# A change to a kernel

A Trainium2 kernel in raw Bass. Each change is traced through the code before it is run; then its result is given, and at the end why.

## The inputs

The reference program's inputs, by name, type and shape:

~~~text
x: float32 [2, 512, 128]
ctx_768: float32 [2, 154, 96]
g_xattn: float32 [1]
g_ffn: float32 [1]
L0_xattn_Wq: float32 [128, 128]
L0_xattn_bq: float32 [128]
L0_xattn_Wk: float32 [96, 128]
L0_xattn_bk: float32 [128]
L0_xattn_Wv: float32 [96, 128]
L0_xattn_bv: float32 [128]
L0_xattn_Wo: float32 [128, 128]
L0_xattn_bo: float32 [128]
L0_ffn_gate_w: float32 [128, 8]
L0_ffn_w1: float32 [8, 128, 512]
L0_ffn_b1: float32 [8, 512]
L0_ffn_w2: float32 [8, 512, 128]
L0_ffn_b2: float32 [8, 128]
~~~

## The kernel

This version passes the check below. Parts that the changes do not touch are left out, as marked.

~~~python
from contextlib import ExitStack
import concourse.bass as bass
from concourse import mybir
F32 = mybir.dt.float32
BF16 = mybir.dt.bfloat16
I32 = mybir.dt.int32
ALU = mybir.AluOpType
ACT = mybir.ActivationFunctionType
AX = mybir.AxisListType
P = 128
NB, NQ, C = 2, 512, 128
NK, CK = 154, 96
H, D = 16, 8
T = NB * NQ // P
TB = NQ // P
KL = NK - P
G, J = 4, 4
PR = H // 2
M = G // 2
RB = 3
E, FF = 8, 512
# ... lines 22 to 28 stand in the diff
DV = D + 1
# ... lines 30 to 36 stand in the diff
CLAMP = 1e4
LIMIT = 0.95 * CLAMP / SCALE
GD, GA, GP = 14, 4, 4
# ... lines 40 to 46 stand in the diff
m0.2 m0.3 m0.4 f0 q1 qc1 m0.5 m0.6 v0 m0.7 m0.8 qT1 m0.9 w0.3 m1.0 sh0
m1.1 m1.2 w0.3 s0.0 w0.2 s0.1 s0.2 s0.3 m1.3 x1 s0.4 s0.5 s0.6 s0.7 m1.4 q2
# ... lines 49 to 51 left out
s1.9 s1.10 s1.11 qT3 tu0.1 m2.7 s1.12 m2.8 s1.13 ph1.0 m2.9 s1.14 m3.0 s1.15 pv1.0 oc1.0
# ... lines 53 to 63 stand in the diff
    for word in ORDER.split():
        head, _, n = word.partition(".")
# ... lines 66 to 73 stand in the diff
    def __init__(self, place, before):
        self.place, self.before, self.turn, self.scores_before = place, before, None, None
def fillings(steps):
    last, count, open_, of = [0, 0], 0, None, {}
    held, scored = [0, 0], [None, None]
    def new(score):
        place = min((n for n in range(2) if open_ is None or n != open_[0].place), key=lambda n: held[n])
# ... lines 81 to 103 left out
def program(nc, a, out):
    ctx = ExitStack()
    with ctx:
        def sb(name, shape, dt=F32):
            return ctx.enter_context(nc.sbuf_tensor(name, shape, dt))
        def sem(name):
            return ctx.enter_context(nc.semaphore(name))
# ... lines 111 to 113 left out
        bias = sb("bias_rows", [P, 4, C])
# ... lines 115 to 119 left out
        w1 = sb("w1", [C, E, FF]); w2 = sb("w2", [P, E, FC, C])
        b1r = sb("b1_rows", [E * FC, P]); b2 = sb("b2", [P, E, C])
        zf = sb("zeros_f", [P, P]); zb = sb("zeros_b", [P, P], BF16)
# ... lines 123 to 133 stand in the diff
        cxT = sb("context_T", [CK1, NB * P])
# ... lines 135 to 146 left out
        rcs = sb("sum_reciprocals", [P, U * M * UT * 2 * J])
# ... lines 148 to 168 stand in the diff
        xg = qT[:].rearrange("p r q -> p (r q)").bitcast(F32)[:, 0:NBLK * ROW].rearrange("p (i c) -> p i c", i=NBLK)
        old = qs[:].rearrange("p t r c m -> p (t r c m)").bitcast(F32)
        w1c = old[:, 0:4 * FF].rearrange("p (s f) -> p s f", s=4)
        yo = old[:, 6 * FF:7 * FF].rearrange("p (s f) -> p s f", s=4)
        yb = old[:, 7 * FF:7 * FF + 2 * C].rearrange("p (s f) -> p s f", s=2)
        flat = pt[:].rearrange("p n c q -> p n (c q)")
# ... lines 175 to 181 left out
        gn = sb("numbers", [P, NB * H]); gnc = sb("numbers_count", [P, 1]); others = sb("others", [P, 1], I32)
        ring = [ctx.enter_context(nc.psum_tensor(f"ring{i}", [P, 512], F32)) for i in range(RB)]
        pa = [ctx.enter_context(nc.psum_tensor(f"wide{i}", [P, 1024], F32)) for i in range(2)]
        pv = ctx.enter_context(nc.psum_tensor("pv", [P, 512], F32))
        turned = [pv, ring[2]]
        x_in = [sem(f"x_in{i}") for i in range(NB)]; cx_in = sem("cx_in"); cxL_in = sem("cxL_in"); gates_in = sem("gates_in")
        wq_in = sem("wq_in"); wk_in = sem("wk_in"); wv_in = sem("wv_in"); weights_spread = sem("weights_spread"); weights_zero = sem("weights_zero"); wo_in = sem("wo_in")
        bq_in = sem("bq_in"); bk_in = sem("bk_in"); bo_in = sem("bo_in")
# ... lines 190 to 196 stand in the diff
        std_ready = sem("std_ready"); xl_ready = sem("xl_ready"); xl_scaled = sem("xl_scaled"); xbl_ready = sem("xbl_ready")
        cmean_ready = sem("cmean_ready")
# ... lines 199 to 203 left out
        ring_full = sem("ring_full"); ring_free = sem("ring_free")
        half_full = sem("half_full"); half_free = sem("half_free"); wide_full = sem("wide_full"); wide_free = sem("wide_free"); pv_full = sem("pv_full"); oT_ready = sem("oT_ready")
# ... lines 206 to 214 stand in the diff
        b1_ready = sem("b1_ready"); gathered = [sem(f"gathered{i}") for i in range(NBLK)]
        xgT_ps = sem("xgT_ps"); xgT_ready = sem("xgT_ready"); w1c_ready = sem("w1c_ready"); b1c_ready = sem("b1c_ready")
        h_ps = sem("h_ps"); hidden_ready = sem("hidden_ready")
        y_ps = sem("y_ps"); yb_ready = sem("yb_ready"); yo_ready = sem("yo_ready")
# ... lines 219 to 228 stand in the diff
            if s[0] == "score" and fills[s][0][1] == 3:
                exps[fills[s][0][0]] = len(exps)
        turn_of = {n: w.turn for w, n in exps.items()}
        at_ring = {s: n for n, s in enumerate(ringed)}
        freed = [sum(x[0] not in ("out", "kLT") for x in ringed[:n + 1]) for n in range(len(ringed))]
# ... lines 234 to 250 left out
        def _(sp):
# ... lines 252 to 270 left out
            for h in range(2):
                es = slice(h * E // 2, (h + 1) * E // 2)
# ... lines 273 to 291 stand in the diff
                landed(i)
# ... lines 293 to 298 left out
        def _(act):
# ... lines 300 to 303 left out
            act.wait_ge(zeros, 1)
# ... lines 305 to 316 stand in the diff
                kind, u, n = s
# ... lines 318 to 417 left out
                elif kind == "fold1":
                    nc.scalar.activation(wo[:, C:], bank[:, 0:E], ACT.Copy).then_inc(folded, 1)
                    nc.scalar.activation(bog[:], bank[:, E:2 * E], ACT.Copy).then_inc(folded, 1)
                    nc.scalar.activation(xl[:, 0:TB, :].rearrange("p t e -> p (t e)"), bank[:, 2 * E:2 * E + TB * E], ACT.Copy
# ... lines 422 to 427 stand in the diff
                        act.wait_ge(ring_full, at_ring[("turn", (pvs - 2) // M, (pvs - 2) % M)] + 1)
                    nc.scalar.activation(oT[:, pvs % 2, :], pv[:, 0:UQ], ACT.Copy).then_inc(oT_ready, 1)
# ... lines 430 to 436 left out
            with act.If(act.value_load(odd[0:1, 0:1], min_val=0, max_val=P * P) > 0):
# ... lines 438 to 445 left out
                        nc.scalar.activation(gpT[0:KL, NQ:], pa[1][0:KL, NQ:], ACT.Copy).then_inc(gp_act, 1)
# ... lines 447 to 452 stand in the diff
            def copy_turned(i):
                act.wait_ge(xgT_ps, i + 1)
# ... lines 455 to 489 left out
        def _(pool):
# ... lines 491 to 588 left out
            nc.gpsimd.iota(ip_i[:], [[0, 1]], base=0, channel_multiplier=1).then_inc(iotas, 1)
            nc.gpsimd.memset(ones[:], 1.0).then_inc(iotas, 1)
# ... lines 591 to 617 stand in the diff
            pool.wait_ge(std_ready, 1)
            nc.gpsimd.tensor_tensor(xl[:, 0:TB, :], xl[:, 0:TB, :], std[:, 0:TB].unsqueeze(2).to_broadcast([P, TB, E]),
# ... lines 620 to 622 left out
            for u in range(U):
                ts = slice(UT * u, UT * u + UT)
                if u >= TB // UT:
# ... lines 626 to 671 stand in the diff
                    for i in range(a_, min(a_ + 2, NBLK)):
                        scatter(i)
        @block.vector
        def _(dve):
            chain = {"sem": dv, "count": 0}
            def link(ins):
                chain["count"] += 1
                ins.then_inc(chain["sem"], 1)
                dve.wait_ge(chain["sem"], chain["count"])
# ... lines 681 to 697 left out
            for b in range(NB):
                for part in range(2):
                    at = STK + H * part
                    o = ks[:, b * PR:(b + 1) * PR].rearrange("p r a m -> p (r a m)")[:, at:at + (P + 1) * (H - 1) + 1:P + 1]
                    nc.vector.memset(o, 1.0).then_inc(ks_ready[b], 1)
            nc.vector.memset(cxT[CK:CK1, :], 1.0).then_inc(ctx_ones, 1)
            dve.wait_ge(cleared_cx, 1)
# ... lines 705 to 758 stand in the diff
                    ex[i] = nc.vector.value_load(be[0:1, i:i + 1], min_val=0, max_val=E - 1)
            def weights(i):
                if i >= 4:
                    dve.wait_ge(h_ps, FC * (i - 3))
                src = w1[:].rearrange("d e f -> d (e f)")[:, bass.ds(ex[i] * FF, FF)]
# ... lines 764 to 767 left out
            def step(s):
                kind, u, n = s
                if kind == "first":
# ... lines 771 to 775 left out
                    weights(u)
# ... lines 777 to 793 stand in the diff
                    nc.vector.tensor_copy(qT[STK:P, 2:, uq], qT[STK:P, 0:1, uq].to_broadcast([P - STK, PR - 2, UQ])
# ... lines 795 to 898 left out
                elif kind == "out":
                    dve.wait_ge(ring_full, r + 1)
# ... lines 901 to 918 stand in the diff
                elif kind == "stat":
                    dve.wait_ge(x2_ready, U * n + u + 1)
                    for t in range(UT * u, UT * u + UT):
                        last = nc.vector.bn_stats(st2[:, t, :], x2[:, t, :])
                    link(last)
# ... lines 924 to 933 stand in the diff
            dve.wait_ge(ring_free, odd_known)
            is_odd = dve.value_load(odd[0:1, 0:1], min_val=0, max_val=P * P)
            with dve.If(is_odd > 0):
                chain["sem"], chain["count"], before = gp_link, 0, chain["count"]
# ... lines 938 to 974 left out
                with dve.If(dve.value_load(others[0:1, 0:1], min_val=0, max_val=P * NB * H * TB * NK) > 0):
                    for t in range(T):
                        nc.vector.tensor_copy(xn[:, t, :], ring[0][:, (t // TB) * C:(t // TB) * C + C]).then_inc(gp_out, 1)
# ... lines 978 to 993 stand in the diff
                dve.wait_ge(gathered[i], 16)
                if i >= 2:
                    dve.wait_ge(yo_ready, i - 1)
                if i < AT_ONCE:
                    dve.wait_ge(b2c_ready, AT_ONCE)
                    src = b2c[:, i, :]
# ... lines 1000 to 1013 stand in the diff
                weights(i + AT_ONCE)
# ... lines 1015 to 1017 left out
            used = blocks_used(dve)
# ... lines 1019 to 1049 left out
        def _(pe):
            def stay_warm(where, n):
                for _ in range(n):
                    nc.tensor.matmul(where[:, 0:512], zb[:], zb[:].unsqueeze(1).to_broadcast([P, 4, P]), start=True, stop=True)
# ... lines 1054 to 1065 stand in the diff
                    r = at_ring[s]
                    bank = ring[r % RB]
                    if r >= RB:
                        before = ringed[r - RB]
# ... lines 1070 to 1251 left out
                elif kind == "back":
                    if n == 0:
                        pe.wait_ge(ring_free, freed[at_ring[("turn", u, M - 1)]])
                    for t in range(UT):
# ... lines 1256 to 1261 stand in the diff
                elif kind == "out":
                    pe.wait_ge(ring_free, freed[at_ring[("back", u, n)]])
                    pe.wait_ge(wo_in, 16)
                    pe.wait_ge(folded, 2)
                    for t in range(UT):
# ... lines 1267 to 1301 stand in the diff
            is_odd = pe.value_load(odd[0:1, 0:1], min_val=0, max_val=P * P)
            with pe.If(is_odd > 0):
# ... lines 1304 to 1348 left out
                last.then_inc(gp_mean, 1)
# ... lines 1350 to 1369 stand in the diff
                if i >= 2:
# ... lines 1371 to 1441 left out
~~~

## The check

Each version is built for the chip and then run in the instruction-level simulator with its race detector on. The run must end, and the outputs must be finite and agree with the reference within bounds. A version can fail by a data race, a semaphore race, a deadlock, NaN or inf, wrong values, a read of memory that it has not written, or a refusal by the build. The simulator fills memory that was never written with NaN and refuses most reads of bytes that still belong to an earlier tile.

## Change 1, to the kernel above

~~~diff
--- before.py
+++ after.py
@@ -22,7 +22,9 @@
 FC = FF // P
 NBLK = T + E - 1
 CE = C + E
-ROW = 2 * C + E
+ROW = 2 + 2 * C
+ROOM = T * P
+NOWHERE = 2 * T * P
 NPT = 6
 STK = 96
 NC = 6
@@ -30,7 +32,6 @@
 CK1 = CK + 1
 U, UT = 4, 2
 UQ = UT * P
-AHEAD = 8
 AT_ONCE = 3
 CH = (J + 1) * G
 SCALE = float(D) ** -0.5
@@ -40,7 +41,7 @@
 EPS = 1e-5
 NAMES_OF = {"w": "warm", "c": "ctxT", "x": "xT", "k": "k", "l": "k2", "q": "q", "kT": "kT", "qT": "qT", "kL": "kLT", "v": "v",
             "f": "fold0", "lf": "left", "g": "fold1", "m": "max", "sh": "shift", "sp": "spread", "s": "score", "pv": "pv",
-            "tu": "turn", "ba": "back", "ou": "out", "st": "stat", "ro": "route", "no": "norm", "wt": "weight", "er": "early", "rk": "rank", "sl": "slots", "fi": "first", "pl": "places", "la": "lanes", "in": "inverse", "ta": "tally", "ch": "check",
+            "tu": "turn", "ba": "back", "ou": "out", "st": "stat", "ro": "route", "no": "norm", "nx": "normed", "wt": "weight", "er": "early", "fi": "first", "pl": "places", "ta": "tally", "ch": "check",
             "qc": "qcopy", "ph": "pvleft", "oc": "ocopy"}
 ORDER = """
 w0.11 c0 k0 l0 w1.2 x0 q0 qc0 kT0 lf0 w0.8 qT0 kL0 kT1 m0.0 m0.1
@@ -53,11 +54,11 @@
 m3.1 s1.16 sh2 s1.17 m3.2 sp2 s1.18 s1.19 tu1.0 s2.0 s2.1 s2.2 m3.3 s2.3 s2.4 m3.4
 ph1.1 s2.5 s2.6 s2.7 m3.5 s2.8 pv1.1 m3.6 ba0 oc1.1 s2.9 s2.10 s2.11 tu1.1 s2.12 m3.7
 s2.13 s2.14 m3.8 s2.15 ph2.0 m3.9 pv2.0 s2.16 s2.17 s2.18 ba1 sh3 oc2.0 s2.19 sp3 ou0
-s3.0 s3.1 st0 s3.2 s3.3 s3.4 s3.5 ph2.1 s3.6 pv2.1 oc2.1 s3.7 tu2.0 s3.8 s3.9 s3.10
-tu2.1 s3.11 s3.12 s3.13 s3.14 s3.15 ou1 ba2 s3.16 ph3.0 s3.17 pv3.0 s3.18 oc3.0 ro0 st1
-s3.19 ou2 st2 ro1 ph3.1 pv3.1 tu3.0 oc3.1 w1.2 tu3.1 no0 w1.3 ba3 er0 ta3 w1.1
-ou3 st3 ro2 wt0 no1 w1.6 rk0 sl0 wt1 pl0 la0 w2.6 in0 w2.2 ch3 w2.4
-fi0 fi1 fi2
+s3.0 s3.1 st0 s3.2 ou1 s3.3 st1 s3.4 s3.5 ro0 ph2.1 s3.6 pv2.1 oc2.1 s3.7 tu2.0
+s3.8 er0 s3.9 no0 s3.10 tu2.1 s3.11 s3.12 nx0 s3.13 s3.14 wt0 s3.15 ba2 s3.16 ph3.0
+s3.17 pv3.0 s3.18 oc3.0 s3.19 ou2 st2 ro1 ph3.1 pv3.1 tu3.0 oc3.1 w1.2 tu3.1 no1 w1.3
+ba3 er1 wt1 nx1 w1.1 ou3 st3 ro2 no2 w1.6 er2 nx2 wt2 pl0 ta3 w2.6
+w2.2 ch3 w2.4 fi0 fi1 fi2
 """
 def plan():
     steps = []
@@ -66,8 +67,6 @@
         steps.append((NAMES_OF[head[:-1]], int(head[-1]), int(n or 0)))
     return steps
 RT = ((0, TB), (TB, T - UT), (T - UT, T))
-TE = T - UT
-NT = ((0, TE), (TE, T))
 WIDE = ("ctxT", "xT", "v", "fold0", "fold1", "kT", "qT", "shift")
 RING = ("k", "k2", "q", "kLT", "max", "turn", "back", "check", "out")
 class Wide:
@@ -123,11 +122,11 @@
         idf = sb("ident_f", [P, P]); idb = sb("ident_b", [P, P], BF16)
         lmask = sb("left_mask", [P, J])
         mhalf = sb("minus_half", [P, T]); warm = sb("warm", [P, 2])
-        iota_i = sb("iota_i", [P, P], I32); io = sb("iota", [P, P]); iob = sb("iota_b", [P, P], BF16)
+        iota_i = sb("iota_i", [P, P], I32); io = sb("iota", [P, P])
         ip_i = sb("iota_p_i", [P, 1], I32); ip = sb("iota_p", [P, 1])
         one8 = sb("ones8", [P, E]); earlier = sb("earlier", [P, E])
         hi128 = sb("multiples_of_128", [P, NBLK + 1])
-        tri = sb("before", [P, P], BF16); ones = sb("ones", [P, P], BF16)
+        tri = sb("before", [P, P], BF16); ones = sb("ones", [P, P], BF16); share = sb("room_share", [P, E], BF16)
         st = sb("bn_stats", [P, T, 6]); mv = sb("mean_var", [P, T, 2])
         ve = sb("var_eps", [P, T]); rstd = sb("rstd", [P, T])
         xn = sb("x_normed", [P, T, C]); xnT = sb("x_normed_T", [P, T * P])
@@ -148,21 +147,20 @@
         fine = sb("fine", [P, T * H]); finec = sb("fine_count", [P, 1], BF16)
         odd = sb("odd", [P, 1], I32)
         tg = sb("tanh_gates", [P, 2]); xb = sb("x_plus_bias", [P, T, CE])
-        row = sb("row", [P, T, ROW])
-        xn2, x2, logits = row[:, :, 0:C], row[:, :, C:2 * C], row[:, :, 2 * C:2 * C + E]
-        rows = nc.dram_tensor("rows", (T * P, ROW), F32, kind="Internal").ap()
+        row = sb("row", [P, T, ROW + E])
+        xn2, x2, logits = row[:, :, 2:2 + C], row[:, :, 2 + C:ROW], row[:, :, ROW:]
+        rows = nc.dram_tensor("rows", (E * ROOM, ROW), F32, kind="Internal").ap()
         st2 = sb("bn_stats2", [P, T, 6]); mv2 = sb("mean_var2", [P, T, 2])
         rstd2 = sb("rstd2", [P, T])
-        lmax = sb("logit_max", [P, T]); nrstd2 = sb("minus_rstd2", [P, T]); lmin = sb("minus_scaled_max", [P, T]); le = sb("logit_exp", [P, T, E])
+        lmax = sb("logit_max", [P, T]); nrstd2 = sb("minus_rstd2", [P, T]); ld = sb("logit_below_max", [P, T, E]); le = sb("logit_exp", [P, T, E])
         ve2 = sb("var_eps2", [P, T]); ls = sb("exp_sum", [P, T]); lr = sb("exp_sum_recip", [P, T]); shift2 = sb("minus_mean_rstd", [P, T])
         eq = sb("is_max", [P, T, E]); em = sb("best", [P, T]); oh = sb("one_hot", [P, T, E], BF16)
         nbk = sb("blocks_gt", [P, E, T]); nb = sb("blocks", [P, E])
-        base = sb("first_block", [P, E]); end = sb("block_end", [P, E])
-        sl = sb("slot_of_expert", [P, T, E]); slot = sb("slot", [P, T])
-        ge = sb("block_ge", [P, T, NBLK + 1]); hs = sb("block_number", [P, T]); lo = sb("slot_in_block", [P, T])
-        olo = sb("slot_one_hot", [P, T, P], BF16); rhs = sb("block_one_hot", [P, T, 3, NBLK], BF16)
-        tokf = sb("slot_token", [P, NBLK]); gi = sb("gather_index", [P, NBLK], I32)
-        sif = sb("scatter_f", [P, NBLK]); si = sb("scatter_index", [P, NBLK], I32)
+        end = sb("block_end", [P, E]); lack = sb("blocks_lacking", [P, E])
+        sl = sb("slot_of_expert", [P, T, E]); slot = sb("slot", [P, T], I32)
+        si = sb("scatter_index", [P, NBLK], I32)
+        lacks = sb("block_lacks", [P, NBLK, E]); gap = sb("block_gap", [P, NBLK]); startf = sb("block_start_f", [P, NBLK])
+        start = sb("block_start", [P, NBLK], I32)
         bge = sb("block_past", [P, NBLK, E]); bef = sb("block_expert_f", [P, NBLK])
         be = sb("block_expert", [P, NBLK], I32); ub = sb("blocks_used", [P, 1], I32)
         b1 = sb("b1_T", [P, E * FC]); xgT = sb("gathered_T", [P, 2, P]); b1c = sb("b1_of_block", [P, 4, FC]); b2c = sb("b2_of_block", [P, AT_ONCE, C])
@@ -190,7 +188,7 @@
         gw_in = sem("gw_in"); w1_in = sem("w1_in"); w2_in = sem("w2_in"); b1_in = sem("b1_in"); b2_in = sem("b2_in")
         zeros = sem("zeros"); ident = sem("ident"); mask_step = sem("mask_step"); act_warm = sem("act_warm")
         ones_ready = sem("ones_ready"); iotas = sem("iotas"); consts2 = sem("consts2"); gates_ready = sem("gates_ready")
-        cleared_cx = sem("cleared_cx"); cleared_half = sem("cleared_half"); ctx_ones = sem("context_ones"); cleared_ksL = sem("cleared_ksL"); cleared_kLT = sem("cleared_kLT")
+        cleared_cx = sem("cleared_cx"); cleared_half = sem("cleared_half"); filled = sem("filled"); ctx_ones = sem("context_ones"); cleared_ksL = sem("cleared_ksL"); cleared_kLT = sem("cleared_kLT")
         cleared_ks = sem("cleared_ks"); cleared_qs = sem("cleared_qs"); cleared_v = sem("cleared_v")
         cleared_ms = sem("cleared_ms")
         gw_mean = sem("gw_mean"); gwc_ready = sem("gwc_ready"); folded = sem("folded"); bog_ready = sem("bog_ready")
@@ -206,9 +204,9 @@
         shift_ready = sem("shift_ready"); shift_begun = sem("shift_begun"); shift_spread = sem("shift_spread"); tally_ready = sem("tally_ready")
         xb_ready = sem("xb_ready"); x2_ready = sem("x2_ready")
         aggr2 = sem("aggr2"); rstd2_ready = sem("rstd2_ready"); shift2_ready = sem("shift2_ready"); xn2_ready = sem("xn2_ready")
-        lmax_ready = sem("lmax_ready"); nrstd2_ready = sem("nrstd2_ready"); le_ready = sem("le_ready"); weight_ready = sem("weight_ready"); rows_out = sem("rows_out")
-        oh_ready = sem("oh_ready"); rank_ps = sem("rank_ps"); rank_read = sem("rank_read"); olo_ready = sem("olo_ready"); lo_ready = sem("lo_ready"); inv_ps = sem("inv_ps")
-        index_ready = sem("index_ready"); weights_again = sem("weights_again"); b2c_ready = sem("b2c_ready"); expert_ready = sem("expert_ready")
+        ld_ready = sem("ld_ready"); nrstd2_ready = sem("nrstd2_ready"); le_ready = sem("le_ready"); weight_ready = sem("weight_ready"); xn2_last = sem("xn2_last"); placed = sem("placed")
+        oh_ready = sem("oh_ready"); rank_ps = sem("rank_ps"); rank_read = sem("rank_read"); slot_ready = sem("slot_ready"); start_ready = sem("start_ready"); si_ready = sem("si_ready")
+        weights_again = sem("weights_again"); b2c_ready = sem("b2c_ready"); expert_ready = sem("expert_ready")
         gp_dve = sem("general_dve"); gp_pe = sem("general_pe"); gp_act = sem("general_act")
         gp_link = sem("general_link"); gp_mean = sem("general_mean"); gp_out = sem("general_out")
         gp_left = sem("general_left"); gp_left_ready = sem("general_left_ready")
@@ -219,10 +217,9 @@
         scattered = [sem(f"scattered{i}") for i in range(4)]
         steps = plan()
         again = [(kind, u, 1) for u in range(U) for kind in ("back", "out", "stat")]
-        again += [("route", r, 1) for r in range(len(RT))]
-        again += [(kind, r, 1) for r in range(len(NT)) for kind in ("norm", "weight")]
-        again += [(kind, 0, 1) for kind in ("early", "rank", "slots", "places", "lanes", "inverse")]
-        ringed = [s for s in steps + again if s[0] in RING]
+        again += [(kind, r, 1) for r in range(len(RT)) for kind in ("route", "norm", "normed", "weight", "early")]
+        again += [("places", 0, 1)]
+        ringed = [s for s in steps + again if s[0] in RING or s[:2] == ("early", 0)]
         fills = fillings(steps)
         exps = {}
         for s in steps:
@@ -273,19 +270,37 @@
                 sp.dma_start(w1[:, es, :], w1v[:, es, :]).then_inc(w1_in, 16)
                 for e in range(h * E // 2, (h + 1) * E // 2):
                     sp.dma_start(w2[:, e], w2v[:, e]).then_inc(w2_in, 16)
-            rv = rows.rearrange("(t p) c -> p t c", p=P)
-            def rows_of(n):
-                for r, (lo_, hi_) in enumerate(NT):
-                    sp.wait_ge(weight_ready, len(NT) * n + r + 1)
-                    sp.wait_ge(xn2_ready, T * n + hi_)
-                    sp.dma_start(rv[:, lo_:hi_, :], row[:, lo_:hi_, :]).then_inc(rows_out, 16)
-            rows_of(0)
+            flat_rows = rows.rearrange("(p n) c -> p (n c)", p=P).rearrange("p (m z) -> p m z", z=P)
+            parts = E * ROOM * ROW // P // P
+            def fill():
+                for n in range(E):
+                    m = slice(parts * n // E, parts * (n + 1) // E)
+                    sp.dma_start(flat_rows[:, m, :], zf[:].unsqueeze(1).to_broadcast([P, m.stop - m.start, P])).then_inc(filled, 16)
+            def load_blocks(n):
+                sp.wait_ge(start_ready, n + 1)
+                at = {}
+                def address(i):
+                    at[i] = sp.value_load(start[0:1, i:i + 1], min_val=0, max_val=E * ROOM - P)
+                for i in range(4):
+                    address(i)
+                sp.wait_ge(placed, 16 * T * (n + 1))
+                for i in range(NBLK):
+                    sp.dma_start(xg[:, i, :], rows[bass.ds(at[i], P), :]).then_inc(gathered[i], 16)
+                    if i + 4 < NBLK:
+                        address(i + 4)
+            sp.wait_ge(zeros, 1)
+            fill()
+            load_blocks(0)
             sp.wait_ge(ring_free, odd_known)
             with sp.If(sp.value_load(odd[0:1, 0:1], min_val=0, max_val=P * P) > 0):
-                sp.wait_ge(rows_out, 16 * len(NT))
-                rows_of(1)
+                for i in range(NBLK):
+                    sp.wait_ge(gathered[i], 16)
+                fill()
+                load_blocks(1)
                 sp.wait_ge(expert_ready, 4)
             used = blocks_used(sp)
+            for i in range(NBLK):
+                sp.wait_ge(gathered[i], 16)
             def landed(i):
                 sp.wait_ge(scattered[i % 4], 16 * (i // 4 + 1))
             for i in range(T):
@@ -305,12 +320,17 @@
             nc.scalar.activation(warm[:, 0:1], zf[:, 0:1], ACT.Exp).then_inc(act_warm, 1)
             pvs = 0
             def exponentials(s):
-                lo_, hi_ = NT[s[1]]
-                act.wait_ge(shift2_ready, 2 * (len(NT) * s[2] + s[1] + 1))
+                lo_, hi_ = RT[s[1]]
+                act.wait_ge(ld_ready, len(RT) * s[2] + s[1] + 1)
+                act.wait_ge(rstd2_ready, len(RT) * s[2] + s[1] + 1)
                 for t in range(lo_, hi_):
-                    nc.scalar.activation(le[:, t, :], logits[:, t, :], ACT.Exp, bias=lmin[:, t:t + 1], scale=rstd2[:, t:t + 1],
+                    nc.scalar.activation(le[:, t, :], ld[:, t, :], ACT.Exp, scale=rstd2[:, t:t + 1],
                                          accum_out=ls[:, t:t + 1]).then_inc(le_ready, 1)
-                for t in range(lo_, hi_):
+            def normed(s):
+                if s[1] == len(RT) - 1:
+                    return
+                act.wait_ge(shift2_ready, (len(RT) - 1) * s[2] + s[1] + 1)
+                for t in range(*RT[s[1]]):
                     nc.scalar.activation(xn2[:, t, :], x2[:, t, :], ACT.Identity, bias=shift2[:, t:t + 1],
                                          scale=rstd2[:, t:t + 1]).then_inc(xn2_ready, 1)
             for s in steps:
@@ -422,6 +442,8 @@
                                          ).then_inc(wide_free, 1)
                 elif kind == "norm":
                     exponentials(s)
+                elif kind == "normed":
+                    normed(s)
                 elif kind == "ocopy":
                     act.wait_ge(pv_full, pvs + 1)
                     if pvs >= 2:
@@ -447,6 +469,8 @@
                 for s in again:
                     if s[0] == "norm":
                         exponentials(s)
+                    elif s[0] == "normed":
+                        normed(s)
                 act.wait_ge(expert_ready, 4)
                 act.wait_ge(act_warm, 2)
                 nc.scalar.activation(warm[:, 1:2], warm[:, 0:1], ACT.Gelu).then_inc(act_warm, 1)
@@ -591,27 +615,37 @@
             nc.gpsimd.memset(one8[:], 1.0).then_inc(iotas, 1)
             pool.wait_ge(iotas, 4)
             nc.gpsimd.tensor_copy(io[:], iota_i[:]).then_inc(consts2, 1)
-            nc.gpsimd.tensor_copy(iob[:], iota_i[:]).then_inc(consts2, 1)
-            nc.gpsimd.memset(base[:, 0:1], 0.0).then_inc(consts2, 1)
             nc.gpsimd.tensor_copy(ip[:], ip_i[:]).then_inc(consts2, 1)
             nc.gpsimd.affine_select(out=tri[:], in_=ones[:], compare_op=ALU.is_gt, fill=0.0, base=0,
                                     pattern=[[1, P]], channel_multiplier=-1).then_inc(consts2, 1)
-            pool.wait_ge(consts2, 5)
+            pool.wait_ge(consts2, 3)
             nc.gpsimd.tensor_scalar(earlier[:], io[:, 0:E], -0.5 / E, 0.5, ALU.mult, ALU.add).then_inc(consts2, 1)
             nc.gpsimd.tensor_scalar(hi128[:], io[:, 0:NBLK + 1], float(P), None, ALU.mult).then_inc(consts2, 1)
+            nc.gpsimd.tensor_scalar(share[:], io[:, 0:E], float(ROOM // P), None, ALU.mult).then_inc(consts2, 1)
+            pool.wait_ge(consts2, 6)
+            nc.gpsimd.tensor_scalar(row[:, :, 1], hi128[:, 0:T], ip[:], -float(NOWHERE), ALU.add, ALU.add).then_inc(consts2, 1)
             def inverse_std2(r, n):
-                ts = slice(*NT[r])
-                at = len(NT) * n + r
-                pool.wait_ge(aggr2, T * n + NT[r][1])
+                ts = slice(*RT[r])
+                at = len(RT) * n + r
+                pool.wait_ge(aggr2, T * n + RT[r][1])
                 nc.gpsimd.tensor_scalar(ve2[:, ts], mv2[:, ts, 1], EPS, None, ALU.add).then_inc(pl, 1)
                 pool.wait_ge(pl, at + 1)
                 nc.gpsimd.tensor_tensor(rstd2[:, ts], ve2[:, ts], mhalf[:, ts], ALU.pow).then_inc(rstd2_ready, 1)
-                pool.wait_ge(lmax_ready, len(RT) * n + 2 + r)
-                pool.wait_ge(rstd2_ready, at + 1)
-                nc.gpsimd.tensor_scalar(nrstd2[:, ts], rstd2[:, ts], -1.0, None, ALU.mult).then_inc(nrstd2_ready, 1)
-                pool.wait_ge(nrstd2_ready, at + 1)
-                nc.gpsimd.tensor_tensor(lmin[:, ts], lmax[:, ts], nrstd2[:, ts], ALU.mult).then_inc(shift2_ready, 1)
-                nc.gpsimd.tensor_tensor(shift2[:, ts], mv2[:, ts, 0], nrstd2[:, ts], ALU.mult).then_inc(shift2_ready, 1)
+                if r < len(RT) - 1:
+                    pool.wait_ge(rstd2_ready, at + 1)
+                    nc.gpsimd.tensor_scalar(nrstd2[:, ts], rstd2[:, ts], -1.0, None, ALU.mult).then_inc(nrstd2_ready, 1)
+                    pool.wait_ge(nrstd2_ready, (len(RT) - 1) * n + r + 1)
+                    nc.gpsimd.tensor_tensor(shift2[:, ts], mv2[:, ts, 0], nrstd2[:, ts], ALU.mult).then_inc(shift2_ready, 1)
+            def place(t, n):
+                r = next(r for r, (lo_, hi_) in enumerate(RT) if t < hi_)
+                pool.wait_ge(slot_ready, len(RT) * n + r + 1)
+                pool.wait_ge(weight_ready, len(RT) * n + r + 1)
+                if r < len(RT) - 1:
+                    pool.wait_ge(xn2_ready, RT[-1][0] * n + t + 1)
+                else:
+                    pool.wait_ge(xn2_last, UT * n + t - RT[r][0] + 1)
+                nc.gpsimd.indirect_dma_start(rows[:], bass.IndirectOffsetOnAxis(ap=slot[:, t:t + 1], axis=0), row[:, t, 0:ROW],
+                                             None).then_inc(placed, 16)
             pool.wait_ge(wide_free, fills[("fold1", 0, 0)][0].turn)
             pool.wait_ge(gates_ready, 1)
             nc.gpsimd.tensor_scalar(bog[:], bog[:], tg[:, 0:1], None, ALU.mult).then_inc(bog_ready, 1)
@@ -626,46 +660,34 @@
                     pool.wait_ge(xl_ready, u - TB // UT + 1)
                 nc.gpsimd.tensor_tensor(xb[:, ts, C:], xl[:, ts, :], bog[:].unsqueeze(1).to_broadcast([P, UT, E]),
                                         ALU.add).then_inc(xbl_ready, 1)
-            def early_lanes(n, tiles):
-                pool.wait_ge(lo_ready, n + 1)
-                for t in tiles:
-                    nc.gpsimd.tensor_scalar(olo[:, t, :], iob[:], lo[:, t:t + 1], None, ALU.is_equal).then_inc(olo_ready, 1)
+            pool.wait_ge(consts2, 7)
+            pool.wait_ge(filled, 16 * E)
             inverse_std2(0, 0)
-            early_lanes(0, range(TE // 2))
+            for t in range(*RT[0]):
+                place(t, 0)
             inverse_std2(1, 0)
-            early_lanes(0, range(TE // 2, TE))
+            place(RT[1][0], 0)
+            inverse_std2(2, 0)
+            for t in range(RT[1][0] + 1, T):
+                place(t, 0)
             ov = out.rearrange("b q c -> (b q) c")
-            def gather(i):
-                nc.gpsimd.indirect_dma_start(xg[:, i, :], None, rows[:], bass.IndirectOffsetOnAxis(ap=gi[:, i:i + 1], axis=0)
-                                             ).then_inc(gathered[i], 16)
             def scatter(i):
+                pool.wait_ge(si_ready, i + 1)
                 pool.wait_ge(yo_ready, i + 1)
                 nc.gpsimd.indirect_dma_start(ov, bass.IndirectOffsetOnAxis(ap=si[:, i:i + 1], axis=0),
                                              yo[:, i % 4, :], None, bounds_check=T * P - 1,
                                              oob_is_err=False).then_inc(scattered[i % 4], 16)
-            pool.wait_ge(rows_out, 16 * len(NT))
-            pool.wait_ge(index_ready, 1)
-            for i in range(AHEAD):
-                gather(i)
             pool.wait_ge(ring_free, odd_known)
             with pool.If(pool.value_load(odd[0:1, 0:1], min_val=0, max_val=P * P) > 0):
-                inverse_std2(0, 1)
-                inverse_std2(1, 1)
-                early_lanes(1, range(TE))
-                pool.wait_ge(rows_out, 2 * 16 * len(NT))
-                pool.wait_ge(index_ready, 4)
+                pool.wait_ge(filled, 2 * 16 * E)
+                for r in range(len(RT)):
+                    inverse_std2(r, 1)
+                    for t in range(*RT[r]):
+                        place(t, 1)
                 pool.wait_ge(expert_ready, 4)
-                for i in range(AHEAD):
-                    pool.wait_ge(gathered[i], 16)
-                    gather(i)
             used = blocks_used(pool)
-            pool.wait_ge(index_ready, 2)
             for i in range(T):
                 scatter(i)
-                if AHEAD + 2 * i < NBLK:
-                    with pool.If(used > AHEAD + 2 * i):
-                        for j in range(AHEAD + 2 * i, min(AHEAD + 2 * i + 2, NBLK)):
-                            gather(j)
             with ExitStack() as nest:
                 for a_ in range(T, NBLK, 2):
                     nest.enter_context(pool.If(used > a_))
@@ -705,54 +727,37 @@
             nc.vector.memset(cxL[CK:CK1, :, :, 0:KL], 1.0).then_inc(ctx_ones, 1)
             statistics(0)
             normalise()
-            def early(n):
-                dve.wait_ge(rank_ps, 2 * n + 1)
-                got = pv[:, 0:TE * E].rearrange("p (t e) -> p t e", e=E)
-                nc.vector.tensor_tensor(sl[:, 0:TE, :], got, oh[:, 0:TE, :], ALU.mult).then_inc(rank_read, 1)
-                dve.wait_ge(rank_read, n + 1)
-                link(nc.vector.tensor_reduce(slot[:, 0:TE], sl[:, 0:TE, :], AX.X, ALU.add))
-                link(nc.vector.tensor_tensor(ge[:, 0:TE, 0:TE], slot[:, 0:TE].unsqueeze(2).to_broadcast([P, TE, TE]),
-                                             hi128[:, 1:TE + 1].unsqueeze(1).to_broadcast([P, TE, TE]), ALU.is_ge))
-                link(nc.vector.tensor_reduce(hs[:, 0:TE], ge[:, 0:TE, 0:TE], AX.X, ALU.add))
-                nc.vector.scalar_tensor_tensor(lo[:, 0:TE], hs[:, 0:TE], -float(P), slot[:, 0:TE], ALU.mult, ALU.add
-                                               ).then_inc(lo_ready, 1)
-            def blocks_of(n):
+            def early(s):
+                r, n = s[1:]
+                lo_, hi_ = RT[r]
+                if r == 0:
+                    dve.wait_ge(ring_full, at_ring[s] + 1)
+                    got, read = ring[at_ring[s] % RB][:, 0:TB * E], ring_free
+                else:
+                    dve.wait_ge(rank_ps, 2 * n + r)
+                    got, read = pv[:, (lo_ - TB) * E:(hi_ - TB) * E], rank_read
+                nc.vector.tensor_tensor(sl[:, lo_:hi_, :], got.rearrange("p (t e) -> p t e", e=E), oh[:, lo_:hi_, :], ALU.mult
+                                        ).then_inc(read, 1)
+                dve.wait_ge(read, freed[at_ring[s]] if r == 0 else 2 * n + r)
+                with nc.allow_low_precision("whole numbers under 8192"):
+                    nc.vector.tensor_reduce(slot[:, lo_:hi_], sl[:, lo_:hi_, :], AX.X, ALU.add).then_inc(slot_ready, 1)
+            def places_of(n):
                 dve.wait_ge(rank_ps, 2 * n + 2)
-                cnt = pv[:, T * E:T * E + E]
+                cnt = pv[:, TB * E:TB * E + E]
                 link(nc.vector.tensor_tensor(nbk[:], cnt.unsqueeze(2).to_broadcast([P, E, T]),
                                              hi128[:, 0:T].unsqueeze(1).to_broadcast([P, E, T]), ALU.is_gt))
                 link(nc.vector.tensor_reduce(nb[:], nbk[:], AX.X, ALU.add))
-                link(nc.vector.tensor_tensor_scan(base[:, 1:E], one8[:, 1:E], nb[:, 0:E - 1], 0.0, ALU.mult, ALU.add))
-            def slots_of(n):
-                link(nc.vector.scalar_tensor_tensor(sl[:], base[:].unsqueeze(1).to_broadcast([P, T, E]), float(P),
-                                                    pv[:, 0:T * E].rearrange("p (t e) -> p t e", e=E), ALU.mult, ALU.add))
-                link(nc.vector.tensor_tensor(sl[:], sl[:], oh[:], ALU.mult))
-                link(nc.vector.tensor_reduce(slot[:], sl[:], AX.X, ALU.add))
-            def places_of(n):
-                link(nc.vector.tensor_tensor(ge[:], slot[:].unsqueeze(2).to_broadcast([P, T, NBLK + 1]),
-                                        hi128[:].unsqueeze(1).to_broadcast([P, T, NBLK + 1]), ALU.is_ge))
-                link(nc.vector.tensor_reduce(hs[:, TE:], ge[:, TE:, 1:], AX.X, ALU.add))
-                link(nc.vector.scalar_tensor_tensor(lo[:, TE:], hs[:, TE:], -float(P), slot[:, TE:], ALU.mult, ALU.add))
-            def lanes_of(n):
-                for t in range(TE, T):
-                    nc.vector.tensor_scalar(olo[:, t, :], iob[:], lo[:, t:t + 1], None, ALU.is_equal).then_inc(olo_ready, 1)
-                link(nc.vector.tensor_tensor(rhs[:, :, 0, :], ge[:, :, 0:NBLK], ge[:, :, 1:NBLK + 1], ALU.subtract))
-                nc.vector.tensor_scalar(rhs[:, :, 1, :], rhs[:, :, 0, :], ip[:], None, ALU.mult).then_inc(olo_ready, 1)
-                nc.vector.tensor_tensor(rhs[:, :, 2, :], rhs[:, :, 0, :], hi128[:, 0:T].unsqueeze(2).to_broadcast([P, T, NBLK]),
-                                        ALU.mult).then_inc(olo_ready, 1)
-                link(nc.vector.tensor_tensor(end[:], base[:], nb[:], ALU.add))
+                link(nc.vector.tensor_tensor_scan(end[:], one8[:], nb[:], 0.0, ALU.mult, ALU.add))
+                nc.vector.tensor_copy(ub[:], end[:, E - 1:E]).then_inc(expert_ready, 1)
+                link(nc.vector.tensor_scalar(lack[:], nb[:], -1.0, float(ROOM // P), ALU.mult, ALU.add))
                 link(nc.vector.tensor_tensor(bge[:], io[:, 0:NBLK].unsqueeze(2).to_broadcast([P, NBLK, E]),
                                              end[:].unsqueeze(1).to_broadcast([P, NBLK, E]), ALU.is_ge))
+                link(nc.vector.tensor_tensor(lacks[:], bge[:], lack[:].unsqueeze(1).to_broadcast([P, NBLK, E]), ALU.mult))
+                link(nc.vector.tensor_reduce(gap[:], lacks[:], AX.X, ALU.add))
+                link(nc.vector.scalar_tensor_tensor(startf[:], gap[:], float(P), hi128[:, 0:NBLK], ALU.mult, ALU.add))
+                nc.vector.tensor_scalar(start[:], startf[:], float(E * ROOM - P), None, ALU.min).then_inc(start_ready, 1)
                 link(nc.vector.tensor_reduce(bef[:], bge[:], AX.X, ALU.add))
                 nc.vector.tensor_scalar(be[:], bef[:], float(E - 1), None, ALU.min).then_inc(expert_ready, 1)
-                nc.vector.tensor_copy(ub[:], end[:, E - 1:E]).then_inc(expert_ready, 1)
-            def indices_of(n):
-                dve.wait_ge(inv_ps, n + 1)
-                inv = ring[1][:, 0:3 * NBLK].rearrange("p (a i) -> p a i", a=3)
-                link(nc.vector.tensor_reduce(tokf[:], inv[:, 1:3].rearrange("p a i -> p i a"), AX.X, ALU.add))
-                nc.vector.tensor_copy(gi[:], tokf[:]).then_inc(index_ready, 1)
-                link(nc.vector.scalar_tensor_tensor(sif[:], inv[:, 0], -float(2 * T * P), tokf[:], ALU.mult, ALU.add))
-                nc.vector.tensor_scalar(si[:], sif[:], float(2 * T * P), None, ALU.add).then_inc(index_ready, 1)
             ex = {}
             def load_expert(i):
                 if i < NBLK:
@@ -777,17 +782,14 @@
                     nc.vector.tensor_copy(b2c[:, u, :], b2[:].rearrange("p e c -> p (e c)")[:, bass.ds(ex[u] * C, C)]
                                           ).then_inc(b2c_ready, 1)
                 if kind == "early":
-                    early(n)
-                if kind == "rank":
-                    blocks_of(n)
-                if kind == "slots":
-                    slots_of(n)
+                    early(s)
                 if kind == "places":
                     places_of(n)
-                if kind == "lanes":
-                    lanes_of(n)
-                if kind == "inverse":
-                    indices_of(n)
+                if kind == "normed" and u == len(RT) - 1:
+                    dve.wait_ge(rstd2_ready, len(RT) * n + u + 1)
+                    for t in range(*RT[u]):
+                        nc.vector.tensor_scalar(xn2[:, t, :], x2[:, t, :], mv2[:, t, 0:1], rstd2[:, t:t + 1],
+                                                ALU.subtract, ALU.mult).then_inc(xn2_last, 1)
                 if kind == "spread":
                     uq = slice(UQ * u, UQ * u + UQ)
                     dve.wait_ge(wide_free, fills[("shift", u, 0)][0].turn)
@@ -901,18 +903,19 @@
                     dve.wait_ge(xb_ready, 3)
                     dve.wait_ge(xbl_ready, u + 1)
                     ts = slice(UT * u, UT * u + UT)
-                    nc.vector.scalar_tensor_tensor(row[:, ts, C:], bank[:, 0:UT * CE].rearrange("p (t c) -> p t c", c=CE),
+                    nc.vector.scalar_tensor_tensor(row[:, ts, 2 + C:], bank[:, 0:UT * CE].rearrange("p (t c) -> p t c", c=CE),
                                                    tg[:, 0:1], xb[:, ts, :], ALU.mult, ALU.add).then_inc(x2_ready, 1)
                 elif kind == "route":
                     ts = slice(*RT[u])
                     shape = [P, RT[u][1] - RT[u][0], E]
                     dve.wait_ge(consts2, 7)
                     dve.wait_ge(x2_ready, U * n + RT[u][1] // UT)
-                    nc.vector.tensor_reduce(lmax[:, ts], logits[:, ts, :], AX.X, ALU.max).then_inc(lmax_ready, 1)
-                    dve.wait_ge(lmax_ready, len(RT) * n + u + 1)
-                    link(nc.vector.tensor_tensor(eq[:, ts, :], logits[:, ts, :], lmax[:, ts].unsqueeze(2).to_broadcast(shape),
-                                                 ALU.is_equal))
-                    link(nc.vector.tensor_tensor(eq[:, ts, :], eq[:, ts, :], earlier[:].unsqueeze(1).to_broadcast(shape), ALU.add))
+                    link(nc.vector.tensor_reduce(lmax[:, ts], logits[:, ts, :], AX.X, ALU.max))
+                    nc.vector.tensor_tensor(ld[:, ts, :], logits[:, ts, :], lmax[:, ts].unsqueeze(2).to_broadcast(shape),
+                                            ALU.subtract).then_inc(ld_ready, 1)
+                    dve.wait_ge(ld_ready, len(RT) * n + u + 1)
+                    link(nc.vector.scalar_tensor_tensor(eq[:, ts, :], ld[:, ts, :], 0.0, earlier[:].unsqueeze(1).to_broadcast(shape),
+                                                        ALU.is_ge, ALU.add))
                     link(nc.vector.tensor_reduce(em[:, ts], eq[:, ts, :], AX.X, ALU.max))
                     nc.vector.tensor_tensor(oh[:, ts, :], eq[:, ts, :], em[:, ts].unsqueeze(2).to_broadcast(shape),
                                             ALU.is_equal).then_inc(oh_ready, 1)
@@ -924,10 +927,10 @@
                     for t in range(UT * u, UT * u + UT):
                         nc.vector.bn_aggr(mv2[:, t, :], st2[:, t, :]).then_inc(aggr2, 1)
                 elif kind == "weight":
-                    ts = slice(*NT[u])
-                    dve.wait_ge(le_ready, T * n + NT[u][1])
+                    ts = slice(*RT[u])
+                    dve.wait_ge(le_ready, T * n + RT[u][1])
                     link(nc.vector.reciprocal(lr[:, ts], ls[:, ts]))
-                    nc.vector.tensor_scalar(row[:, ts, 2 * C], lr[:, ts], tg[:, 1:2], None, ALU.mult).then_inc(weight_ready, 1)
+                    nc.vector.tensor_scalar(row[:, ts, 0], lr[:, ts], tg[:, 1:2], None, ALU.mult).then_inc(weight_ready, 1)
             for s in steps:
                 step(s)
             dve.wait_ge(bk_in, 16)
@@ -978,16 +981,17 @@
                     dve.wait_ge(gp_out, T)
                 nc.vector.tensor_copy(gm[:, 0:1], gnc[:]).then_inc(gp_link, 1)
                 chain["count"] += 1
-                for i in range(AHEAD):
+                for i in range(NBLK):
                     dve.wait_ge(gathered[i], 16)
                 for s in again:
                     step(s)
+                dve.wait_ge(expert_ready, 4)
                 for i in range(AT_ONCE):
                     load_expert(i)
                     link(nc.vector.tensor_copy(b2c[:, i, :], b2[:].rearrange("p e c -> p (e c)")[:, bass.ds(ex[i] * C, C)]))
                     link(nc.vector.tensor_copy(w1c[:, i, :], w1[:].rearrange("d e f -> d (e f)")[:, bass.ds(ex[i] * FF, FF)]))
                     nc.vector.tensor_copy(b1c[:, i, :], b1[:, bass.ds(ex[i] * FC, FC)]).then_inc(weights_again, 1)
-                for i in range(AHEAD):
+                for i in range(NBLK):
                     dve.wait_ge(gathered[i], 32)
                 chain["sem"], chain["count"] = dv, before
             def weighted_bias(i):
@@ -1000,14 +1004,15 @@
                 else:
                     src = b2[:].rearrange("p e c -> p (e c)")[:, bass.ds(ex[i] * C, C)]
                 g = xg[:, i, :]
-                nc.vector.scalar_tensor_tensor(yb[:, i % 2, :], src, g[:, 2 * C:2 * C + 1], g[:, C:2 * C], ALU.mult, ALU.add
+                nc.vector.scalar_tensor_tensor(yb[:, i % 2, :], src, g[:, 0:1], g[:, 2 + C:ROW], ALU.mult, ALU.add
                                                ).then_inc(yb_ready, 1)
+                nc.vector.tensor_scalar(si[:, i:i + 1], g[:, 1:2], float(NOWHERE), None, ALU.add).then_inc(si_ready, 1)
             def finish(i):
                 dve.wait_ge(yb_ready, i + 1)
                 dve.wait_ge(y_ps, i + 1)
                 if i >= 4:
                     dve.wait_ge(scattered[i % 4], 16 * (i // 4))
-                nc.vector.scalar_tensor_tensor(yo[:, i % 4, :], ring[i % 2][:, 0:C], xg[:, i, 2 * C:2 * C + 1], yb[:, i % 2, :],
+                nc.vector.scalar_tensor_tensor(yo[:, i % 4, :], ring[i % 2][:, 0:C], xg[:, i, 0:1], yb[:, i % 2, :],
                                                ALU.mult, ALU.add).then_inc(yo_ready, 1)
             for i in range(T - AT_ONCE):
                 load_expert(i + AT_ONCE)
@@ -1054,12 +1059,8 @@
             pvs = [0]
             def step(s):
                 kind, u, n = s
-                if kind == "early":
-                    early(n)
-                if kind == "rank":
-                    rank(n)
-                if kind == "inverse":
-                    inverse(n)
+                if kind == "early" and u:
+                    ranks(u, n)
                 b = u * UT // TB
                 uq = slice(UQ * u, UQ * u + UQ)
                 if s in at_ring:
@@ -1256,6 +1257,8 @@
                         src = xn[:, UT * u + t, :] if n else ot[:, u % 2, t, :]
                         last = nc.tensor.transpose(bank[:, t * P:(t + 1) * P], src, idf[:])
                     last.then_inc(ring_full, 1)
+                elif kind == "early" and u == 0:
+                    first_ranks(bank, n)
                 elif kind == "check":
                     pe.wait_ge(tally_ready, 1)
                     nc.tensor.matmul(bank[:, 0:1], ones[:], finec[:], start=True, stop=True).then_inc(ring_full, 1)
@@ -1267,35 +1270,37 @@
                         last = nc.tensor.matmul(bank[:, t * CE:(t + 1) * CE], onT[:, u % 2, t * P:(t + 1) * P], wo[:],
                                                 start=True, stop=True)
                     last.then_inc(ring_full, 1)
-            def early(n):
+            def within(o, lo_, hi_, width, stop):
+                nc.tensor.matmul(o[:, 0:(hi_ - lo_) * E], tri[:], oh[:, lo_:hi_, :].rearrange("p t e -> p (t e)"),
+                                 start=(lo_ == 0), stop=False, skip_group_check=True)
+                for t in range(lo_, hi_):
+                    n = width - (t - lo_) - 1
+                    if n:
+                        nc.tensor.matmul(o[:, (width - n) * E:width * E], ones[:], oh[:, t:t + 1, :].to_broadcast([P, n, E]),
+                                         start=False, stop=False, skip_group_check=True)
+                return nc.tensor.matmul(o[:, 0:(hi_ - lo_) * E], ones[:], share[:].unsqueeze(1).to_broadcast([P, hi_ - lo_, E]),
+                                        start=False, stop=stop, skip_group_check=True)
+            def ahead_of(o, tiles, width):
+                for t in range(tiles):
+                    nc.tensor.matmul(o[:, 0:width * E], ones[:], oh[:, t:t + 1, :].to_broadcast([P, width, E]),
+                                     start=(t == 0), stop=False, skip_group_check=True)
+            def first_ranks(bank, n):
+                pe.wait_ge(consts2, 7)
+                pe.wait_ge(oh_ready, len(RT) * n + 1)
+                within(bank, 0, TB, TB, True).then_inc(ring_full, 1)
+            def ranks(r, n):
+                lo_, hi_ = RT[r]
+                o = pv[:, (lo_ - TB) * E:]
                 pe.wait_ge(oT_ready, U * M)
                 pe.wait_ge(consts2, 7)
-                pe.wait_ge(oh_ready, len(RT) * n + 2)
-                flat = oh[:].rearrange("p t e -> p (t e)")
-                nc.tensor.matmul(pv[:, 0:TE * E], tri[:], flat[:, 0:TE * E], start=True, stop=False, skip_group_check=True)
-                for d in range(1, TE):
-                    last = nc.tensor.matmul(pv[:, d * E:TE * E], ones[:], flat[:, 0:(TE - d) * E], start=False, stop=True,
-                                            skip_group_check=True)
-                last.then_inc(rank_ps, 1)
-            def rank(n):
-                flat = oh[:].rearrange("p t e -> p (t e)")
-                pe.wait_ge(rank_read, n + 1)
-                for t in range(TE):
-                    nc.tensor.matmul(pv[:, TE * E:(T + 1) * E], ones[:], oh[:, t:t + 1, :].to_broadcast([P, T + 1 - TE, E]),
-                                     start=False, stop=False, skip_group_check=True)
-                pe.wait_ge(oh_ready, len(RT) * (n + 1))
-                nc.tensor.matmul(pv[:, TE * E:T * E], tri[:], flat[:, TE * E:], start=False, stop=False, skip_group_check=True)
-                for t in range(TE, T):
-                    last = nc.tensor.matmul(pv[:, (t + 1) * E:(T + 1) * E], ones[:],
-                                            oh[:, t:t + 1, :].to_broadcast([P, T - t, E]), start=False, stop=(t == T - 1),
-                                            skip_group_check=True)
-                last.then_inc(rank_ps, 1)
-            def inverse(n):
-                pe.wait_ge(olo_ready, (T + 2) * (n + 1))
-                for t in range(T):
-                    last = nc.tensor.matmul(ring[1][:, 0:3 * NBLK], olo[:, t, :], rhs[:, t].rearrange("p a i -> p (a i)"),
-                                            start=(t == 0), stop=(t == T - 1))
-                last.then_inc(inv_ps, 1)
+                width = hi_ - lo_
+                if r == 2:
+                    pe.wait_ge(rank_read, 2 * n + 1)
+                    width += 1
+                pe.wait_ge(oh_ready, len(RT) * n + r)
+                ahead_of(o, lo_, width)
+                pe.wait_ge(oh_ready, len(RT) * n + r + 1)
+                within(o, lo_, hi_, width, True).then_inc(rank_ps, 1)
             for s in steps:
                 step(s)
             pe.wait_ge(ring_free, odd_known)
@@ -1350,20 +1355,18 @@
                 pe.wait_ge(gp_link, 4)
                 for s in again:
                     step(s)
-                pe.wait_ge(index_ready, 4)
                 pe.wait_ge(expert_ready, 4)
                 pe.wait_ge(weights_again, AT_ONCE)
-                for i in range(AHEAD):
+                for i in range(NBLK):
                     pe.wait_ge(gathered[i], 32)
             stay_warm(pa[0], 7)
-            pe.wait_ge(index_ready, 1)
             pe.wait_ge(w2_in, 16 * E)
             pe.wait_ge(expert_ready, 2)
             def turn_rows(i):
                 pe.wait_ge(gathered[i], 16)
                 if i >= 2:
                     pe.wait_ge(xgT_ready, i - 1)
-                nc.tensor.transpose(turned[i % 2][:, 0:P], xg[:, i, 0:C], idf[:]).then_inc(xgT_ps, 1)
+                nc.tensor.transpose(turned[i % 2][:, 0:P], xg[:, i, 2:2 + C], idf[:]).then_inc(xgT_ps, 1)
             def first_half(i):
                 pe.wait_ge(xgT_ready, i + 1)
                 pe.wait_ge(w1c_ready, i + 1)
~~~

### Trace

1. Hunks in order.
- Constants: ROW = 258, ROOM = 1024, NOWHERE = 2048; AHEAD, NT and TE go.
- ORDER: ou1, st1 and ro0 move earlier among u = 3's scores, er0, no0 and wt0 move into them, and nx0 is new there; rk, sl, la and in go.
- Buffers: `share`, `ld`, `lack`, `lacks`, `gap`, `startf`, `start`; `slot` becomes I32; `row` is [P, 8, 266]; `rows` is [8192, 258].
- Semaphores: `filled`, `ld_ready`, `xn2_last`, `placed`, `slot_ready`, `start_ready`, `si_ready`. `("early", 0)` joins the ring.
- SP: fills `rows` with zeros and loads blocks at register addresses.
- ACT: exponentials of `ld`; `normed` for r = 0, 1.
- Pool: constants, `inverse_std2`, `place`; gathers go.
- DVE: `early(s)`, `places_of`, `normed` for r = 2, the route through `ld`, `si` per block.
- PE: `first_ranks` in a ring bank, `ranks` in `pv`; the inverse goes.

2. Layout. `xn2` is 2:130, `x2` 130:258, `logits` 258:266. The out step writes `row[:, ts, 2 + C:]`, 136 wide, equal to CE. Column 0 comes from weight, column 1 from Pool. The DMA takes 0:258, so every byte has a writer. `xg` needs 15*258 = 3870 floats, fewer than the former 15*264 = 3960.

3. Pool constants. io, ip and tri make `consts2` 3. earlier, hi128 and share make 6, `pool.wait_ge(consts2, 6)`, then column 1 makes 7. Column 1 is 128t + p - 2048. DVE and PE wait for 7, and Pool waits for 7 before placing. All three are covered.

4. Are the ranks right? `share` is 8e, at most 56, exact in bf16; `ones` sums 128 partitions to 1024e.
- r = 0: tri on columns 0:32 with start; t = 0 adds to tiles 1..3, t = 3 has n = 0.
- r = 1: `ahead_of` adds tiles 0..3 to two columns of tiles, start at t = 0.
- r = 2: o begins at column 16, width 3; tiles 0..5 are added to all three, t = 6 to the last two, t = 7 to the last. `share` covers only two, so columns 32:40 hold pure counts, which `cnt = pv[:, TB * E:TB * E + E]` reads.

5. Does r = 2's start hurt r = 1 in the same bank? The Trainium skill's PSUM page says `first_mm` clears the bits of the whole bank and leaves data alone. r = 1's group has ended, and `pe.wait_ge(rank_read, 2 * n + 1)` orders r = 1's read before the next matmul. `rank_ps` is 1 then 2, and 3 then 4 with n = 1. The collision closes on that wait.

6. Ring. `first_ranks` increments `ring_full` once, and DVE's multiply increments `ring_free` once, matching `freed`. Could DVE's wait on `freed[at_ring[s]]` be met by another engine's later increment? The engines that free turn and max are in left-out lines; PE's own reuse waits on `ring_free` count cumulatively, so they need the same ordering. The printed lines show no second incrementer. The check's bank shifts by one, and the target of warm step w2 is also unseen.

7. Slots. The product is at most 8191, exact in fp32; the reduce to I32 stands in `allow_low_precision`. It waits for the multiply before reading `sl`. `slot_ready` is r + 1, and `place` waits for it.

8. Place, n = 0. t = 0 waits for slot 1, weight 1, `xn2_ready` 1. t = 4 waits for slot 2, weight 2, xn2 5. t = 7 waits for slot 3, weight 3, `xn2_last` 2. Are fill writes still in flight? parts = 8192*258/16384 = 129; slices 129n//8 cover 0..129; eight DMAs give 128, and Pool waits for `filled` 16*E. Slots are distinct by expert and rank, so no placed row meets another.

9. Deadlock. Pool places 0..3 before `inverse_std2(1, 0)`; these need er0, nx0 and wt0, and none waits for Pool beyond `rstd2` and `shift2` of r = 0. ACT's no1 needs `rstd2_ready` 2, after those places. Pool then places tile 4, needing er1, wt1 and nx1, all ahead of no2 in ORDER. DVE's nx2 waits for `rstd2_ready` 3, from `inverse_std2(2, 0)` next. PE's er0 needs ro0, which needs ou1, both earlier. PE's er1 waits for `oT_ready` 8 after oc3.1. No cycle appears.

10. Counts: `rstd2_ready` 3n + r + 1, `nrstd2_ready` and `shift2_ready` 2n + r + 1, `aggr2` 4, 6, 8. `pl` keeps one increment per call. `le_ready` 4, 6, 8. All match their producers.

11. Route. `ld` is zero exactly at the maximum; `(ld >= 0) + earlier` picks the first one. exp(rstd2 * ld) equals the old exponent. r = 2's `normed` computes (x - mean) * rstd after Pool has waited for all of `aggr2`.

12. Block starts. For block i of expert e the gap is 8e - end[e-1], so start = 128*(8e + i - end[e-1]). Unused blocks reach 8192 or more and are clipped to 8064, inside `value_load`'s bound and zero-filled. 1024 tokens use at least 8 blocks, so i < T is always real. Empty rows give si = 0 + 2048, dropped by `bounds_check`; real ones give the token.

13. When does SP overwrite qT through `xg`? After `start_ready`, hence `rank_ps` 2, hence PE's er2 after every score; the TensorE page says matmuls complete in program order. `placed` 128 is the full total of eight DMAs, so the loads see landed rows.

14. `be` is now the last `expert_ready` increment and `ub` the first. PE waits for 2. DVE's `first` comes after ta3 and ch3, and its own wait is left out. The general path adds `dve.wait_ge(expert_ready, 4)`. PE overwrites `pv` in turn_rows only past `expert_ready` 2, after the nbk read.

15. General path. DVE waits for all 15 `gathered` at 16 before rewriting `row`; that implies `placed` 128 and all start loads. SP refills after the same waits, Pool places after `filled` 256, SP loads after `start_ready` 2 and `placed` 256, and PE and DVE wait for 32. Pool's `inverse_std2(2, 1)` follows places of r = 1, fed by DVE's early(1) before normed(2). It drains. Whether unseen general code touches qT beyond the former eight blocks is not printed.

16. `si`: column i is written once, with `si_ready` i + 1 before scatter i. Transpose reads 2:130, weight 0, residual 130:258: consistent.

17. Weighing. No printed line yields a fault. The riskiest access is SP's load of `rows` and its write over `qT`, closed by `sp.wait_ge(placed, 16 * T * (n + 1))` and `start_ready`. What remains is unseen: the check's bank shift against w2, and qT in the general path. A pass is forecast.

Verdict before the run: it passes the check (chance of passing: 75 in 100).

### Result

The version passed the check.

## Why change 1 passed

A near version failed with a semaphore race:

~~~text
SemaphoreRace: The program ends on core 0 but no engine of the core is ordered after these semaphore increments. Wait for each on core 0 before the program ends (a plain Pool drain also waits for Pool's own DMAs):
  semaphore $221 gathered12: SP (I-288) (incremented it to 16)
  semaphore $222 gathered13: SP (I-293) (incremented it to 16)
  semaphore $223 gathered14: SP (I-298) (incremented it to 16)
~~~

From that version to this one:

~~~diff
--- before.py
+++ after.py
@@ -300,4 +300,6 @@
                 sp.wait_ge(expert_ready, 4)
             used = blocks_used(sp)
+            for i in range(NBLK):
+                sp.wait_ge(gathered[i], 16)
             def landed(i):
                 sp.wait_ge(scattered[i % 4], 16 * (i // 4 + 1))
@@ -984,4 +986,5 @@
                 for s in again:
                     step(s)
+                dve.wait_ge(expert_ready, 4)
                 for i in range(AT_ONCE):
                     load_expert(i)
~~~

The near version's message ends the program with `gathered12`, `gathered13` and `gathered14` incremented to 16 by SP and no engine ordered after them. The rule comes from the message: some engine must be ordered after each DMA's semaphore increment before the program ends.

The risk comes with this change. Formerly Pool issued `gather(j)` for later blocks under `pool.If(used > AHEAD + 2 * i)`, and only eight were unconditional. Now `load_blocks` loops over all NBLK = 15 blocks whatever `used` is. The consumers printed, such as `pe.wait_ge(gathered[i], 16)` and `dve.wait_ge(gathered[i], 16)`, stand in per-block functions, apart from the loops on the odd path. Blocks past the used count, rounded up to a pair, likely never reach them, since the later blocks are worked under conditions; those loops are partly left out. That only 12 to 14 are named suggests 11 or 12 blocks in use, which is likely, not shown.

The second hunk, `dve.wait_ge(expert_ready, 4)`, stands on the odd path and waits for none of the three semaphores. The first hunk adds, after `used = blocks_used(sp)`, `for i in range(NBLK):` with `sp.wait_ge(gathered[i], 16)`. It is unconditional, so all 15 loads are waited for. If the odd path runs, DVE and PE also wait for 32 on each of the 15, which covers the second round. That path was likely not taken in the near run, where the three semaphores stood at 16.

On a chip. No chip run of this version is shown, and a pass in the simulator leaves that open.

The trace in hindsight. The forecast was right, but no step examined the end of the program: step 1 lists SP's fill and loads and omits the new waits, and step 15 covers only the odd path's waits. Steps 8 and 13 soundly order the placed rows before the loads.

Step 12 is false where it says unused blocks are clipped to 8064, "zero-filled". Rows 8064 to 8191 are the last 128 of expert 7's 1024, and hold tokens if that expert gets more than 896. Blocks past the used count are mostly never scattered, but `scatter` runs in pairs under `pool.If(used > a_)`, so with a count of 9, 11 or 13 one of them is. Its expert is clipped to `E - 1`, which is expert 7, so it would write the same tokens' values again, and wrong values are not expected from it.

Steps 6, 14 and 15 rest on left-out lines. The pass settles the check's bank shift for this run; qT on the odd path is likely not run.

To carry over. When conditional DMAs become unconditional, list each completion semaphore and find a wait that is reached even when its data goes unused, because this checker rejects DMA increments that nothing is ordered after at the program's end.
